# A change to a kernel

A Trainium2 kernel in Tile. Each change is traced through the code before it is run; then its result is given, and at the end why.

## The inputs

From the reference program:

~~~python
kernel_name = 'mk_adaln_attn_ffn_d1_seqx_r4_3b4c06'
~~~

The reference program's inputs, by name, type and shape:

~~~text
x: float32 [32, 64, 1024]
itok_B_0_2: int32 [32]
itok_B_0_7: int32 [32]
L0_cond_W: float32 [1024, 1024]
L0_cond_lora_A: float32 [5, 1024, 32]
L0_cond_lora_B_w: float32 [1024, 32]
L0_attn_w_qkv: float32 [1536, 1024]
L0_attn_b_qkv: float32 [1536]
L0_attn_w_o: float32 [1024, 1024]
L0_attn_b_o: float32 [1024]
L0_cond2_W: float32 [1024, 1024]
L0_cond2_Wr: float32 [8, 1024]
L0_cond2_A: float32 [8, 16, 1024]
L0_cond2_B: float32 [8, 1024, 16]
L0_ffn_W_base: float32 [1024, 1024]
L0_ffn_b_base: float32 [1024]
L0_ffn_W_router: float32 [8, 1024]
L0_ffn_A: float32 [8, 16, 1024]
L0_ffn_B: float32 [8, 1024, 16]
~~~

## The kernel

This version passes the check below.

~~~python
import math
from contextlib import ExitStack
import numpy as np
import concourse.bacc as bacc
import concourse.bass as bass
import concourse.tile as tile
from concourse import mybir
from concourse._compat import with_exitstack
from concourse.bass_utils import run_bass_kernel_spmd
F32 = mybir.dt.float32
I32 = mybir.dt.int32
AF = mybir.ActivationFunctionType
ALU = mybir.AluOpType
AX = mybir.AxisListType
P = 128
D = 1024
KC = D // P
B, S = 32, 64
T = B * S
HD, NH, NKV = 32, 32, 8
E, R = 8, 16
NL, LR = 5, 32
TH = T // 2
BH = TH // S
NT = TH // P
NS = TH // 512
BS = 512 // S
WG = 256
NQ = D + 2 * NKV * HD
NF = D + E * R + E
SCALE = 1.0 / math.sqrt(HD)
_C = {}
_n = 0
for _name, _w in (
    ("ident", P),
    ("cos", S),
    ("sin", S),
    ("mask", S),
    ("parts", 2 * E),
    ("stack", P),
    ("em8", E),
    ("label", 1),
):
    _C[_name] = slice(_n, _n + _w)
    _n += _w
NCONST = _n
def constants():
    c = np.zeros((P, NCONST), np.float32)
    p = np.arange(P)
    c[:, _C["ident"]] = np.eye(P)
    inv = np.float32(1.0) / np.float32(10000.0) ** (np.arange(0, HD, 2, dtype=np.float32) / np.float32(HD))
    ang = np.arange(S, dtype=np.float32)[None, :] * inv.astype(np.float32)[(p % HD) // 2][:, None]
    c[:, _C["cos"]] = np.cos(ang)
    c[:, _C["sin"]] = np.sin(ang) * np.where(p % 2 == 0, -1.0, 1.0)[:, None]
    c[:, _C["mask"]] = np.where(np.arange(S)[None, :] <= (p % S)[:, None], 0.0, -1e20)
    c[:, _C["parts"]] = (p % 32)[:, None] == np.arange(2 * E)[None, :]
    c[:, _C["stack"]] = (p % LR)[:, None] == (p % LR)[None, :]
    c[:, _C["em8"]] = np.arange(E) - E
    c[:, _C["label"]] = (p // LR)[:, None]
    return c
@with_exitstack
def block_kernel(ctx: ExitStack, tc: tile.TileContext, a, out: bass.AP):
    nc = tc.nc
    PSUM = bass.MemoryType.PSUM
    const = ctx.enter_context(tc.tile_pool(name="const", bufs=1))
    xp = ctx.enter_context(tc.tile_pool(name="xp", bufs=1))
    wp = ctx.enter_context(tc.tile_pool(name="wp", bufs=2))
    scratch = ctx.enter_context(tc.tile_pool(name="scratch", bufs=1, space=bass.MemoryType.DRAM))
    tp = ctx.enter_context(tc.tile_pool(name="tp", bufs=11))
    sm = ctx.enter_context(tc.tile_pool(name="sm", bufs=4))
    psum = ctx.enter_context(tc.tile_pool(name="psum", bufs=5, space=PSUM))
    def ps_tile(name):
        return psum.tile([P, 512], F32, tag="ps", name=name)
    def group_bank(name):
        return psum.tile([P, 512], F32, tag="bank", name=name, bufs=3)
    def tmp(name):
        return tp.tile([P, 512], F32, tag="t", name=name)
    def small(name):
        return sm.tile([P, NT, E], F32, tag="small", name=name, bufs=12)
    def resident(name, shape):
        t = const.tile(shape, F32, tag=name, name=name)
        nc.sync.dma_start(t, a[name])
        return t
    cst = const.tile([P, NCONST], F32, tag="consts", name="consts")
    ident, parts = cst[:, _C["ident"]], cst[:, _C["parts"]]
    stack = cst[:, _C["stack"]]
    cos, sin = cst[:, _C["cos"]], cst[:, _C["sin"]]
    mask = cst[:, _C["mask"]]
    em8, labelc = cst[:, _C["em8"]], cst[:, _C["label"]]
    lab_i = const.tile([P, B], I32, tag="lab_i", name="lab_i")
    nc.gpsimd.dma_start(lab_i, a["labels"].partition_broadcast(P))
    lang_i = const.tile([P, B // 2], I32, tag="lang_i", name="lang_i")
    for j in range(2):
        nc.gpsimd.dma_start(lang_i[j * S : (j + 1) * S, :], a["langs"][j].partition_broadcast(S))
    def load_x(hf, then=None):
        t = [xp.tile([P, TH], F32, tag=f"x{kc}", name=f"x{kc}_{hf}") for kc in range(KC)]
        for kc in range(KC):
            nc.sync.dma_start(t[kc], a["xT"][kc, :, hf * TH : (hf + 1) * TH])
            if then is not None:
                then(kc)
        return t
    in_order = ctx.enter_context(ExitStack())
    in_order.enter_context(tc.manual_schedule(engines={mybir.EngineType.SP}))
    a1_first = wp.tile([P, KC, NL * LR], F32, tag="w", name="a1_0")
    nc.sync.dma_start(a1_first[:, :2], a["a1"][:, :2])
    x_first = load_x(0, lambda kc: kc == 0 and nc.sync.dma_start(a1_first[:, 2:], a["a1"][:, 2:]))
    nc.sync.dma_start(cst, a["consts"])
    biases = resident("biases", [P, 10 + 2 * KC])
    bqk, bo, bb = biases[:, 0:10], biases[:, 10 : 10 + KC], biases[:, 10 + KC :]
    bv = const.tile([P, NKV * HD], F32, tag="bv", name="bv")
    nc.gpsimd.dma_start(bv, a["bv"].partition_broadcast(P))
    lab = const.tile([P, B], F32, tag="lab", name="lab")
    nc.vector.tensor_copy(lab, lab_i)
    wrap = const.tile([P, B], F32, tag="wrap", name="wrap")
    nc.vector.tensor_scalar(wrap, lab, 0.0, float(NL), ALU.is_lt, ALU.mult)
    nc.vector.tensor_add(lab, lab, wrap)
    nc.vector.tensor_scalar(lab, lab, 0.0, float(NL - 1), ALU.max, ALU.min)
    pick = const.tile([P, B], F32, tag="pick", name="pick")
    nc.vector.tensor_scalar(pick, lab, labelc, 0.5, ALU.is_equal, ALU.mult)
    pick4 = const.tile([P, B], F32, tag="pick4", name="pick4")
    nc.vector.tensor_scalar(pick4, lab, float(NL - 1), 0.5, ALU.is_equal, ALU.mult)
    lang = const.tile([P, B // 2], F32, tag="lang", name="lang")
    nc.vector.tensor_copy(lang, lang_i)
    nc.vector.tensor_scalar(lang, lang, float(E), None, ALU.subtract)
    lbias = const.tile([P, B // 2, E], F32, tag="lbias", name="lbias")
    nc.vector.tensor_tensor(
        lbias,
        em8.unsqueeze(1).to_broadcast([P, B // 2, E]),
        lang.unsqueeze(2).to_broadcast([P, B // 2, E]),
        ALU.is_equal,
    )
    nc.vector.tensor_scalar(lbias, lbias, 5.0, None, ALU.mult)
    H = KC // 2
    def by_sequence(m):
        return m.rearrange("p (b t) -> p b t", t=S)
    def weight_sums(w, name, s=None):
        h = w.shape[1] // 2
        a11, a12 = w[:, :h, :P], w[:, h:, :P]
        a21, a22 = w[:, :h, P:], w[:, h:, P:]
        if s is None:
            s = wp.tile([P, 4, h, P], F32, tag="s", name=f"s_{name}")
        nc.gpsimd.tensor_add(s[:, 0], a21, a22)
        nc.gpsimd.tensor_sub(s[:, 1], s[:, 0], a11)
        nc.gpsimd.tensor_sub(s[:, 2], a11, a21)
        nc.gpsimd.tensor_sub(s[:, 3], a12, s[:, 1])
        return s
    def column_sums(t, b, cols):
        b11, b12, b21, b22 = b(0, 0), b(0, 1), b(1, 0), b(1, 1)
        t1, t2, t3, t4 = (cols(x) for x in t)
        nc.vector.tensor_sub(t1, b12, b11)
        nc.vector.tensor_sub(t2, b22, t1)
        nc.vector.tensor_sub(t3, b22, b12)
        nc.vector.tensor_sub(t4, b21, t2)
    class Columns:
        def __init__(self, b, n, h, tiles):
            self.b, self.n, self.h, self.tiles = b, n, h, tiles
        def make(self, kc):
            whole = len(self.b(kc, 0).shape) == 2
            column_sums(
                [t[kc] for t in self.tiles],
                lambda i, c: self.b(i * self.h + kc, c),
                lambda t: t[:, : self.n] if whole else by_sequence(t),
            )
        def __call__(self, j, kc):
            return self.tiles[j][kc][:, : self.n]
    def columns(name, pool, b, n, h=H):
        tiles = [pool.tile([P, h, 512], F32, tag=f"sum{j}", name=f"sum{j}_{name}") for j in range(4)]
        return Columns(b, n, h, [[t[:, kc, :] for kc in range(h)] for t in tiles])
    def all_column_sums(name, pool, b, n):
        t = columns(name, pool, b, n)
        for kc in range(H):
            t.make(kc)
        return t
    class Group:
        def __init__(self, name, w, s, t, out, extra=None, known=None, bank=group_bank, late=False):
            self.name, self.out, self.extra, self.known, self.late = name, out, extra, known, late
            self.n, self.b, self.new = t.n, t.b, bank
            h = self.h = w.shape[1] // 2
            self.weights = {"11": w[:, :h, :P], "12": w[:, h:, :P], "22": w[:, h:, P:]}
            for j in range(4):
                self.weights[f"s{j + 1}"] = s[:, j]
            self.t = t
        def right(self, x, kc):
            if x[0] == "t":
                return self.t(int(x[1]) - 1, kc)
            return self.b((int(x[0]) - 1) * self.h + kc, int(x[1]) - 1)
        def bank(self, x):
            return self.new(f"{self.name}_{x}")[:, : self.n]
        def sum(self, x):
            return tmp(f"{self.name}_{x}")[:, : self.n]
        tail = None
        def mult(self, ps, left, right, first=False):
            for kc in range(self.h):
                nc.tensor.matmul(
                    ps,
                    self.weights[left][:, kc, :],
                    self.right(right, kc),
                    start=first and kc == 0,
                    stop=kc == self.h - 1,
                    skip_group_check=True,
                )
            if self.tail is not None:
                lhs, rhs = self.tail(left, right)
                nc.tensor.matmul(ps, lhs, rhs, start=False, stop=True, skip_group_check=True)
        def more(self, ps, r, c):
            if self.extra is not None:
                for lhs, rhs in self.extra(r, c):
                    nc.tensor.matmul(ps, lhs, rhs, start=False, stop=True, skip_group_check=True)
        def tell(self, r, c, add):
            if self.known is not None:
                self.known(r, c, add)
        def p1(self):
            self.x, self.add10 = self.bank("x"), self.sum("p1")
            self.mult(self.x, "11", "11", True)
            nc.scalar.copy(self.add10, self.x)
            self.tell(1, 0, self.add10)
        def p6(self):
            self.y, self.add01 = self.bank("y"), self.sum("u1")
            self.mult(self.y, "s2", "t2", True)
            nc.vector.tensor_add(self.add01, self.y, self.add10)
            self.tell(0, 1, self.add01)
        def p5(self):
            self.z = self.bank("z")
            self.mult(self.z, "s1", "t1", True)
            if not self.late:
                self.more(self.z, 1, 1)
        def p7(self):
            self.mult(self.y, "s3", "t3")
            self.add11 = self.sum("u2")
            nc.vector.tensor_add(self.add11, self.y, self.add10)
            self.tell(1, 1, self.add11)
        def out11(self):
            self.out(1, 1, self.z, self.add11)
        def p2(self):
            self.mult(self.x, "12", "21")
            if not self.late:
                self.out00()
        def out00(self):
            self.more(self.x, 0, 0)
            self.out(0, 0, self.x, None)
        def p3(self):
            self.mult(self.z, "s4", "22")
            self.more(self.z, 0, 1)
            self.out(0, 1, self.z, self.add01)
        def p4(self):
            self.mult(self.y, "22", "t4")
            if not self.late:
                self.out10()
        def out10(self):
            self.more(self.y, 1, 0)
            self.out(1, 0, self.y, self.add10)
        def main(self):
            for step in (self.p1, self.p6, self.p5, self.p7, self.out11, self.p2, self.p3, self.p4):
                step()
        def early(self):
            for step in (self.p1, self.p2, self.p6, self.p5, self.p7, self.out11, self.p4, self.p3):
                step()
        def without_extra(self):
            for step in (self.p1, self.p6, self.p5, self.p7, self.p2, self.p4):
                step()
        def with_extra(self):
            self.more(self.z, 1, 1)
            self.out11()
            self.out00()
            self.p3()
            self.out10()
    class RankGroup(Group):
        def __init__(self, name, w, s, t, out, rank):
            super().__init__(name, w, s, t, out, late=True)
            self.rank = rank
        def rows(self, ps, r, c, at):
            lhs, rhs = self.rank(r, c, slice(at * LR, (at + 1) * LR))
            nc.tensor.matmul(ps, lhs, rhs, start=False, stop=True, skip_group_check=True)
        def together(self):
            for at, (ps, r, c) in enumerate(((self.x, 0, 0), (self.y, 1, 0), (self.z, 1, 1))):
                self.rows(ps, r, c, at)
            self.out11()
            self.out(0, 0, self.x, None)
        def p4(self):
            self.mult(self.y, "22", "t4")
            self.out(1, 0, self.y, self.add10)
        def p3(self):
            self.mult(self.z, "s4", "22")
            self.rows(self.z, 0, 1, 3)
            self.out(0, 1, self.z, self.add01)
        def main(self):
            for step in (self.p1, self.p6, self.p5, self.p7, self.p2, self.together, self.p4, self.p3):
                step()
    def load_w(from_, name):
        w = wp.tile([P, KC, WG], F32, tag="w", name=f"w_{name}")
        nc.sync.dma_start(w, from_)
        return w
    hp = ctx.enter_context(tc.tile_pool(name="hp", bufs=2))
    def ranks(hf, x, a1=None):
        if a1 is None:
            a1 = wp.tile([P, KC, NL * LR], F32, tag="w", name=f"a1_{hf}")
            nc.sync.dma_start(a1, a["a1"])
        low = hp.tile([P, TH], F32, tag="hw", name=f"low_{hf}")
        halves = [slice(s * 512, (s + 1) * 512) for s in range(NS)]
        hps = [ps_tile(f"h1_{hf}_{s}") for s in range(NS)]
        hps4 = [ps_tile(f"h14_{hf}_{s}") for s in range(NS)]
        for k4 in range(0, KC, 4):
            for kc in range(k4, k4 + 4):
                for s, cols in enumerate(halves):
                    nc.tensor.matmul(
                        hps[s], a1[:, kc, :P], x[kc][:, cols], start=(kc == 0), stop=(kc == KC - 1)
                    )
            for s, cols in enumerate(halves):
                for j in range(4):
                    nc.tensor.matmul(
                        hps4[s][j * LR : (j + 1) * LR],
                        a1[:, k4 + j, P:],
                        x[k4 + j][:, cols],
                        start=(k4 == 0),
                        stop=(k4 > 0),
                    )
        for s, cols in enumerate(halves):
            more = tmp(f"low4_{hf}_{s}")
            for d, ps, pk in ((low[:, cols], hps[s], pick), (more, hps4[s], pick4)):
                b0 = hf * BH + s * BS
                nc.vector.tensor_tensor(
                    by_sequence(d),
                    by_sequence(ps),
                    pk[:, b0 : b0 + BS].unsqueeze(2).to_broadcast([P, BS, S]),
                    ALU.mult,
                )
            nc.vector.tensor_add(more, low[:, cols], more)
            ps = ps_tile(f"low_{hf}_{s}")
            nc.tensor.matmul(ps, stack, more, start=True, stop=True)
            nc.scalar.copy(low[:, cols], ps)
        return low
    low_first = ranks(0, x_first, a1_first)
    cqkv = scratch.tile([P, KC, NQ], F32, tag="cqkv", name="cqkv")
    cffn = scratch.tile([P, KC, NF], F32, tag="cffn", name="cffn")
    b1q = const.tile([P, NQ], F32, tag="b1q", name="b1q")
    b1d = const.tile([P, 5, P], F32, tag="b1d", name="b1d")
    b2s = scratch.tile([P, NF], F32, tag="b2s", name="b2s")
    wos = scratch.tile([P, 8, 4, 2, P], F32, tag="wos", name="wos")
    def differences(dst, src, n):
        v = src[:, : n * 2 * P].rearrange("p (g r o) -> p g r o", r=2, o=P)
        nc.gpsimd.tensor_sub(dst, v[:, :, 0, :], v[:, :, 1, :])
    with tc.tile_pool(name="gen", bufs=1) as gen:
        def low_rows(name, low, right, n, dst):
            for at in range(0, n, 512):
                m = min(512, n - at)
                ps = ps_tile(f"{name}_{at}")
                for kc in range(KC):
                    nc.tensor.matmul(
                        ps[:, :m], low[:, kc, :], right[:, kc, at : at + m],
                        start=kc == 0, stop=kc == KC - 1,
                    )
                rows = tmp(f"{name}o_{at}")
                nc.scalar.copy(rows[:, :m], ps[:, :m])
                nc.scalar.dma_start(dst[:, at : at + m], rows[:, :m])
        def rank_rows(name, low, right, n, dst):
            for at in range(0, n, 512):
                ps = ps_tile(f"{name}_{at}")
                for n, kc in enumerate((0, 4, 1, 5, 2, 6, 3, 7)):
                    g = n % 4 * LR
                    nc.tensor.matmul(
                        ps[g : g + LR], low[:, kc, :], right[:, kc, at : at + 512],
                        start=n < 4, stop=n >= 4,
                    )
                rows = tmp(f"{name}o_{at}")
                nc.scalar.copy(rows, ps)
                ps = ps_tile(f"{name}s_{at}")
                nc.tensor.matmul(ps, stack, rows, start=True, stop=True)
                nc.scalar.copy(dst[:, at : at + 512], ps)
        def multiply(name, inner, right, n, dst, at, diagonal=False, more=None, first=None):
            h = n // 2
            def b(kc, c):
                return right[:, kc, c * h : (c + 1) * h]
            t = all_column_sums(name, gen, b, h)
            for g in range(4):
                w = first if g == 0 and first is not None else load_w(a[inner][g], f"{name}{g}")
                def out(r, c, ps, add, g=g):
                    o = tmp(f"{name}{g}{r}{c}")[:, :h]
                    if add is None:
                        nc.scalar.copy(o, ps)
                    else:
                        nc.vector.tensor_add(o, ps, add)
                    if diagonal and r == c:
                        d = o[:, g * P : (g + 1) * P]
                        nc.vector.tensor_add(d, d, ident)
                    nc.scalar.dma_start(dst[:, g + r * H, at + c * h : at + (c + 1) * h], o)
                group = Group(f"{name}{g}", w, weight_sums(w, f"{name}{g}"), t, out)
                if g == 0:
                    group.early()
                else:
                    group.main()
                if more is not None:
                    more(g, w)
        wq = gen.tile([P, KC, D], F32, tag="right", name="wq")
        wkv = gen.tile([P, KC, NQ - D], F32, tag="wkv", name="wkv")
        w3 = gen.tile([P, KC, D], F32, tag="right", name="w3")
        w3x = gen.tile([P, KC, NF - D], F32, tag="w3x", name="w3x")
        w = load_w(a["w1"][0], "cq0")
        b1 = gen.tile([P, KC, LR], F32, tag="b1", name="b1")
        nc.sync.dma_start(b1, a["b1"])
        for kc in (0, 4, 1, 5, 2, 6, 3, 7):
            nc.sync.dma_start(wq[:, kc, :], a["wqkv"][:, kc, :D])
        rank_rows("b1q", b1, wq, D, b1q)
        def load_kv(g, w):
            if g == 1:
                nc.sync.dma_start(wkv, a["wqkv"][:, :, D:])
        multiply("cq", "w1", wq, D, cqkv, 0, more=load_kv, first=w)
        rank_rows("b1kv", b1, wkv, NQ - D, b1q[:, D:])
        differences(b1d, b1q, 5)
        def load_w3(g, w):
            if g == 1:
                nc.sync.dma_start(w3, a["w3"][:, :, :D])
                nc.sync.dma_start(w3x, a["w3"][:, :, D:])
        multiply("ckv", "w1", wkv, NQ - D, cqkv, D, more=load_w3)
        b2 = gen.tile([P, KC, P], F32, tag="w_os", name="b2")
        nc.sync.dma_start(b2, a["b2"])
        low_rows("b2f", b2, w3, D, b2s)
        low_rows("b2x", b2, w3x, NF - D, b2s[:, D:])
        def narrow(g, w):
            for r in range(2):
                ps = ps_tile(f"cx{g}{r}")
                for kc in range(KC):
                    nc.tensor.matmul(
                        ps[:, : NF - D], w[:, kc, r * P : (r + 1) * P], w3x[:, kc, :],
                        start=kc == 0, stop=kc == KC - 1,
                    )
                o = tmp(f"cx{g}{r}")[:, : NF - D]
                nc.scalar.copy(o, ps[:, : NF - D])
                nc.scalar.dma_start(cffn[:, g + r * H, D:], o)
            for n in range(2 * g, 2 * g + 2):
                wo = gen.tile([P, H, WG], F32, tag="w_os", name=f"w_os{n}")
                nc.sync.dma_start(wo, a["wo"][n % 4, :, n // 4 * H : (n // 4 + 1) * H, :])
                s = gen.tile([P, 4, 2, P], F32, tag="s_os", name=f"s_os{n}")
                weight_sums(wo, None, s)
                nc.gpsimd.dma_start(wos[:, n], s)
        multiply("cf", "w2", w3, D, cffn, 0, diagonal=True, more=narrow)
    in_order.close()
    late = {}
    def load_late():
        late["logits"] = const.tile([P, KC, 32], F32, tag="wr", name="wr")
        nc.gpsimd.memset(late["logits"], 0.0)
        nc.sync.dma_start(late["logits"][:, :, :E], a["wr2"])
        nc.sync.dma_start(late["logits"][:, :, E : 2 * E], cffn[:, :, NF - E :])
    def gates_of(n, hf, lgv, more):
        nm = f"r{n}_{hf}"
        def wide(v):
            return v.unsqueeze(2).to_broadcast([P, NT, E])
        def one(name):
            return sm.tile([P, NT], F32, tag="one", name=f"{name}{nm}", bufs=10)
        em = em8.unsqueeze(1).to_broadcast([P, NT, E])
        l1 = small(f"l1{nm}")
        nc.vector.tensor_add(l1, lgv, more)
        def first_max(lv, k):
            m = one(f"m{k}")
            nc.vector.tensor_reduce(m, lv, AX.X, ALU.max)
            eq = small(f"eq{k}{nm}")
            nc.vector.tensor_tensor(eq, lv, wide(m), ALU.is_equal)
            nc.vector.tensor_mul(eq, eq, em)
            i = one(f"i{k}")
            nc.vector.tensor_reduce(i, eq, AX.X, ALU.min)
            oh = small(f"oh{k}{nm}")
            nc.vector.tensor_tensor(oh, em, wide(i), ALU.is_equal)
            return m, oh
        m1, oh1 = first_max(l1, 1)
        l2 = small(f"l2{nm}")
        nc.vector.scalar_tensor_tensor(l2, oh1, -3e38, l1, ALU.mult, ALU.add)
        m2, oh2 = first_max(l2, 2)
        e = one("e")
        nc.vector.tensor_sub(e, m2, m1)
        nc.scalar.activation(e, e, AF.Exp)
        g1 = one("g1")
        nc.vector.tensor_scalar(g1, e, 0.5, 0.5, ALU.mult, ALU.add)
        nc.vector.reciprocal(g1, g1)
        g2 = one("g2")
        nc.vector.tensor_mul(g2, g1, e)
        nc.vector.tensor_mul(oh1, oh1, wide(g1))
        nc.vector.tensor_mul(oh2, oh2, wide(g2))
        nc.vector.tensor_add(oh1, oh1, oh2)
        gates = late["pool"].tile([P, NT, E, R], F32, tag="gates", name=f"gates{nm}")
        nc.gpsimd.tensor_copy(gates, oh1.unsqueeze(3).to_broadcast([P, NT, E, R]))
        return gates
    def scaled(n, hf, h, gates):
        nm = f"r{n}_{hf}"
        both = hp.tile([P, TH], F32, tag="hw", name=f"hw{nm}")
        hw = [both[:, s * 512 : (s + 1) * 512] for s in range(NS)]
        for s in range(NS):
            gp = ps_tile(f"gp{nm}_{s}")
            for i in range(4):
                nc.tensor.transpose(
                    gp[:, i * P : (i + 1) * P],
                    gates[:, s * 4 + i, :, :].rearrange("p e r -> p (e r)"),
                    ident,
                )
            gs = tmp(f"gs{nm}_{s}")
            nc.scalar.copy(gs, gp)
            nc.vector.tensor_mul(hw[s], h[s], gs)
        return hw
    def scoped(name, bufs=1, side="left"):
        return pools.enter_context(tc.tile_pool(name=name, bufs=bufs, side=side, reuse_waits="tile"))
    for hf in range(2):
        x = x_first if hf == 0 else load_x(hf)
        def x_half(kc, c, x=x):
            return x[kc].rearrange("p (b c t) -> p b c t", c=2, t=S)[:, :, c, :]
        pools = ExitStack()
        act = scoped(f"act{hf}")
        ep = scoped(f"e{hf}", 8)
        attention, pools = pools, ExitStack()
        xt = all_column_sums(f"x{hf}", scoped(f"sums_x{hf}"), x_half, 512)
        low = low_first if hf == 0 else ranks(hf, x)
        def low_half(c, low=low):
            return low.rearrange("p (b c t) -> p b c t", c=2, t=S)[:, :, c, :]
        q = act.tile([P, 2, BH, 4, S], F32, tag="q", name=f"q_{hf}")
        k = act.tile([P, 2, BH, S], F32, tag="k", name=f"k_{hf}")
        v = act.tile([P, NT, NKV * HD], F32, tag="v", name=f"v_{hf}")
        def rope(oc, s, raw):
            bs = slice(s, BH, 2)
            dst = q[:, oc // 4, bs, oc % 4, :] if oc < KC else k[:, oc - KC, bs, :]
            c3 = cos.unsqueeze(1).to_broadcast([P, BS, S])
            s3 = sin.unsqueeze(1).to_broadcast([P, BS, S])
            t2 = tmp(f"t2_{hf}_{oc}_{s}")
            rv, t2v = by_sequence(raw), by_sequence(t2)
            nc.vector.stream_shuffle(t2, raw, [i ^ 1 for i in range(32)])
            nc.gpsimd.tensor_mul(rv, rv, c3)
            nc.vector.tensor_mul(t2v, t2v, s3)
            nc.vector.tensor_add(dst, rv, t2v)
        def qk_pair(g):
            w = load_w(cqkv[:, :, g * WG : (g + 1) * WG], f"qk{hf}{g}")
            def out(r, c, ps, add):
                oc = 2 * g + r
                raw = tmp(f"raw_{hf}_{oc}_{c}")
                bias = bqk[:, oc : oc + 1]
                if add is None:
                    nc.scalar.activation(raw, ps, AF.Identity, bias=bias)
                else:
                    nc.vector.scalar_tensor_tensor(raw, ps, bias, add, ALU.add, ALU.add)
                rope(oc, c, raw)
            def rank(r, c, rows):
                b = b1d[rows, g, :] if (r, c) == (0, 1) else b1q[rows, (2 * g + r) * P : (2 * g + r + 1) * P]
                return b, low_half(c)[rows]
            return RankGroup(f"qk{hf}{g}", w, weight_sums(w, f"qk{hf}{g}"), xt, out, rank)
        def v_tile(t):
            ps = ps_tile(f"v_{hf}_{t}")
            for kc in range(KC):
                nc.tensor.matmul(
                    ps[:, :WG], x[kc][:, t * P : (t + 1) * P], wv[:, kc, :], start=(kc == 0), stop=False
                )
            nc.tensor.matmul(
                ps[:, :WG], low[:LR, t * P : (t + 1) * P], b1q[:LR, 5 * WG :], start=False, stop=True
            )
            nc.vector.tensor_add(v[:, t, :], ps[:, :WG], bv)
        def scores(u):
            g, b0 = u // 4, u % 4 * 4
            sc = [ps_tile(f"sc_{hf}_{u}_{j}") for j in range(4)]
            for n in range(8):
                mp, b = n // 4, b0 + n % 4
                for j in range(4):
                    rows = slice(j * HD, (j + 1) * HD)
                    nc.tensor.matmul(
                        sc[j][:, n * S : (n + 1) * S],
                        q[rows, g, b, 2 * mp : 2 * mp + 2, :].rearrange("p m t -> p (m t)"),
                        k[rows, g, b, :],
                        start=True,
                        stop=True,
                    )
            return sc
        units = {}
        def per_key(v):
            return v.rearrange("p (n t) -> p n t", t=S)
        def wide(v):
            return v.unsqueeze(2).to_broadcast([P, 8, S])
        def masked(u):
            units[u] = []
            for j, sc in enumerate(scores(u)):
                e = ep.tile([P, 512], F32, tag="e", name=f"e_{hf}_{u}_{j}")
                nc.vector.tensor_add(
                    per_key(e), per_key(sc), mask.unsqueeze(1).to_broadcast([P, 8, S])
                )
                units[u].append(e)
        def maxima(u, js=range(4)):
            for j in js:
                ev = per_key(units[u][j])
                top = sm.tile([P, 8], F32, tag="top", name=f"top_{hf}_{u}_{j}", bufs=6)
                nc.vector.tensor_reduce(top, ev, AX.X, ALU.max)
                nc.gpsimd.tensor_sub(ev, ev, wide(top))
        def normalised(u):
            for e in units[u]:
                nc.scalar.activation(e, e, AF.Exp, scale=SCALE)
            for two in range(2):
                tot = sm.tile([P, 2, 8], F32, tag="tot", name=f"tot_{hf}_{u}_{two}", bufs=4)
                es = [per_key(e) for e in units[u][2 * two : 2 * two + 2]]
                for i in range(2):
                    nc.vector.tensor_reduce(tot[:, i], es[i], AX.X, ALU.add)
                nc.vector.reciprocal(tot, tot)
                for i in range(2):
                    nc.gpsimd.tensor_mul(es[i], es[i], wide(tot[:, i]))
        def turned(u):
            turned = []
            for j, e in enumerate(units.pop(u)):
                pt = ps_tile(f"pt_{hf}_{u}_{j}")
                for n in range(4):
                    nc.tensor.transpose(pt[:, n * P : (n + 1) * P], e[:, n * P : (n + 1) * P], ident)
                ws = wsp.tile([P, 512], F32, tag="ws", name=f"ws_{hf}_{u}_{j}")
                nc.scalar.copy(ws, pt)
                turned.append(ws)
            return turned
        def values(u, turned):
            g, b0 = u // 4, u % 4 * 4
            av = [ps_tile(f"av_{hf}_{u}_{b}") for b in range(2)]
            for i in range(2):
                for j in range(4):
                    for b in range(2):
                        rows, head = slice(b * S, (b + 1) * S), 4 * g + j
                        nc.tensor.matmul(
                            av[b][j * HD : (j + 1) * HD, i * 256 : (i + 1) * 256],
                            v[rows, b0 // 2 + i, head * HD : (head + 1) * HD],
                            turned[j][rows].rearrange("p (m i q) -> p i m q", m=2, i=2)[:, i],
                            start=True,
                            stop=True,
                        )
            for b in range(2):
                nc.scalar.copy(
                    q[:, g, b0 + b : b0 + 4 : 2, :, :],
                    av[b].rearrange("p (i m t) -> p i m t", i=2, t=S),
                )
        for g in (4, 0, 1, 2):
            qk_pair(g).main()
        if hf == 0:
            load_late()
        def o_columns(G):
            return lambda kc, c: q[:, G, c::2, kc, :]
        def o_load(G, p):
            nm = f"o{hf}{G}{p}"
            w = wp.tile([P, 2, H, WG], F32, tag="w", name=f"w_{nm}")
            s = wp.tile([P, 2, 4, 2, P], F32, tag="s", name=f"s_{nm}")
            for i in range(2):
                nc.sync.dma_start(w[:, i], a["wo"][2 * p + i, :, G * H : (G + 1) * H, :])
                nc.sync.dma_start(s[:, i], wos[:, 4 * G + 2 * p + i])
            return w, s
        def o_sums(G, tiles, u0, u1):
            b0, b1 = 2 * (u0 % 4), 2 * (u1 - 1) % 8 + 2
            def b(i, c, kcs):
                return q[:, G, 2 * b0 + c : 2 * b1 : 2, 2 * i + kcs.start : 2 * i + kcs.stop, :]
            for kcs in [slice(0, 2)] if not isinstance(tiles[0], list) else [slice(0, 1), slice(1, 2)]:
                def cols(t):
                    if isinstance(t, list):
                        return by_sequence(t[kcs.start]).unsqueeze(2)[:, b0:b1]
                    return t.rearrange("p k (b t) -> p b k t", t=S)[:, b0:b1]
                column_sums(tiles, lambda i, c: b(i, c, kcs), cols)
        def o_pairs(G, p, ws, t, banks):
            nm = f"o{hf}{G}{p}"
            w, s = ws
            def group(i):
                g = 2 * p + i
                def known(r, c, add):
                    xo = x_half(g + r * H, c)
                    nc.gpsimd.tensor_add(xo, xo, by_sequence(add))
                def out_o(r, c, ps, add):
                    xo = x_half(g + r * H, c)
                    if G == 0:
                        bias = bo[:, g + r * H : g + r * H + 1]
                        nc.vector.scalar_tensor_tensor(xo, by_sequence(ps), bias, xo, ALU.add, ALU.add)
                    else:
                        nc.vector.tensor_add(xo, by_sequence(ps), xo)
                return Group(f"{nm}{i}", w[:, i], s[:, i], t, out_o, None, known, banks[i])
            return [group(i) for i in range(2)]
        with tc.manual_schedule():
            g = qk_pair(3)
            wv = load_w(cqkv[:, :, 5 * WG :], f"v{hf}")
            g.p1()
            masked(0)
            g.p6()
            maxima(0)
            g.p5()
            g.p7()
            g.p2()
            g.together()
            g.p4()
            normalised(0)
            g.p3()
            pools.close()
            wsp = scoped(f"ws{hf}", 4)
            sums = scoped(f"sums_o{hf}")
            t0 = [sums.tile([P, 2, 512], F32, tag=f"sum{j}", name=f"sum{j}_o{hf}0") for j in range(4)]
            masked(1)
            v_tile(0)
            maxima(1)
            for u, first, second in ((0, 1, 2), (1, 3, 4), (2, 5, 6), (3, 7, None)):
                ws = turned(u)
                v_tile(first)
                normalised(u + 1)
                masked(u + 2)
                if second is not None:
                    v_tile(second)
                maxima(u + 2)
                values(u, ws)
                o_sums(0, t0, u, u + 1)
                if u == 0:
                    wo0 = o_load(0, 0)
            wo1 = o_load(0, 1)
            ot = Columns(o_columns(0), 512, 2, [[t[:, kc, :] for kc in range(2)] for t in t0])
            pairs = o_pairs(0, 0, wo0, ot, (group_bank, group_bank))
            pairs += o_pairs(0, 1, wo1, ot, (group_bank, group_bank))
            for u in range(4, 8):
                o = pairs[u - 4]
                ws = turned(u)
                o.p1()
                if u < 7:
                    normalised(u + 1)
                if u < 6:
                    masked(u + 2)
                o.p6()
                o.p5()
                o.p2()
                o.p7()
                if u < 6:
                    maxima(u + 2, range(2))
                if u == 6:
                    wo0 = o_load(1, 0)
                if u == 7:
                    t1 = [
                        [ep.tile([P, 512], F32, tag="e", name=f"sumo{hf}{j}{kc}") for kc in range(2)]
                        for j in range(4)
                    ]
                    o_sums(1, t1, 4, 7)
                values(u, ws)
                o.out11()
                o.p4()
                if u < 6:
                    maxima(u + 2, range(2, 4))
                o.p3()
            o_sums(1, t1, 7, 8)
            ot = Columns(o_columns(1), 512, 2, t1)
            wo1 = o_load(1, 1)
            pairs = o_pairs(1, 0, wo0, ot, (group_bank, ps_tile))
            pools.close()
            xt = columns(f"y{hf}", scoped(f"sums_y{hf}", side="right"), x_half, 512)
            for p in range(2):
                for step in ("p1", "p6", "p5", "p7", "p2", "p4", "out11", "p3"):
                    for o in pairs:
                        getattr(o, step)()
                    if p == 1 and step in ("p5", "p2"):
                        xt.make(("p5", "p2").index(step))
                pairs = o_pairs(1, 1, wo1, ot, (group_bank, ps_tile))
            attention.close()
        late["pool"] = fp = scoped(f"ffn{hf}", side="right")
        b2f = fp.tile([P, NF], F32, tag="b2f", name=f"b2f_{hf}")
        nc.sync.dma_start(b2f, b2s)
        b3 = fp.tile([P, D], F32, tag="b3", name=f"b3_{hf}")
        nc.sync.dma_start(b3, a["b3"])
        bd = fp.tile([P, 2, P], F32, tag="bd", name=f"bd_{hf}")
        bs = fp.tile([P, 4, 3, P], F32, tag="bs", name=f"bs_{hf}")
        th = fp.tile([P, 4, 512], F32, tag="th", name=f"th_{hf}")
        for kc in range(2, H):
            xt.make(kc)
        lg = ps_tile(f"lg_{hf}")
        for c in range(2):
            rows = ps_tile(f"lgrows_{hf}_{c}")
            for kc in range(KC):
                at = kc % 4 * 32
                nc.tensor.matmul(
                    rows[at : at + 32],
                    late["logits"][:, kc, :],
                    x_half(kc, c),
                    start=(kc < 4),
                    stop=(kc >= 4),
                )
            rs = tmp(f"lgs_{hf}_{c}")
            nc.scalar.copy(rs, rows)
            for i in range(4):
                t = 4 * c + i
                nc.tensor.matmul(
                    lg[:, t * 2 * E : (t + 1) * 2 * E],
                    rs[:, i * P : (i + 1) * P],
                    parts,
                    start=True,
                    stop=True,
                )
        lgv = lg[:, : NT * 2 * E].rearrange("p (t n e) -> p t n e", n=2, e=E)
        lg3 = small(f"lg3_{hf}")
        nc.vector.tensor_copy(lg3, lgv[:, :, 1, :])
        gates2 = gates_of("2", hf, lgv[:, :, 0, :], lbias[:, hf * NT : (hf + 1) * NT, :])
        w = wp.tile([P, KC, WG], F32, tag="w", name=f"w_h{hf}")
        nc.sync.dma_start(w[:, :, :P], a["a2"])
        nc.sync.dma_start(w[:, :, P:], cffn[:, :, D : D + P])
        h = {}
        def out_h(r, c, ps, add):
            h[r, c] = tmp(f"h{hf}{r}{c}")
            if add is None:
                nc.scalar.copy(h[r, c], ps)
            else:
                nc.vector.tensor_add(h[r, c], ps, add)
        Group(f"h{hf}", w, weight_sums(w, f"h{hf}"), xt, out_h).early()
        b2v, b3v = (b[:, :D].rearrange("p (g r o) -> p g r o", r=2, o=P) for b in (b2f, b3))
        for i, b in enumerate((b2v, b3v)):
            nc.gpsimd.tensor_sub(bd[:, i], b[:, 0, 0], b[:, 0, 1])
        nc.gpsimd.tensor_add(bs[:, 0], b2v[:, 1:, 1], b3v[:, 1:, 1])
        nc.gpsimd.tensor_sub(bs[:, 1], bs[:, 0], b2v[:, 1:, 0])
        nc.gpsimd.tensor_sub(bs[:, 2], b2v[:, 1:, 0], b2v[:, 1:, 1])
        nc.gpsimd.tensor_sub(bs[:, 3], b3v[:, 1:, 0], bs[:, 1])
        def ffn_pair(g):
            w = load_w(cffn[:, :, g * WG : (g + 1) * WG], f"f{hf}{g}")
            def out_f(r, c, ps, add):
                oc = 2 * g + r
                o = tmp(f"o_{hf}_{oc}_{c}")
                if add is None:
                    nc.scalar.activation(o, ps, AF.Identity, bias=bb[:, oc : oc + 1])
                else:
                    nc.vector.scalar_tensor_tensor(o, ps, bb[:, oc : oc + 1], add, ALU.add, ALU.add)
                nc.scalar.dma_start(out[oc, :, hf, c, :], o)
            def extra(r, c):
                if (r, c) == (0, 1):
                    return [(bd[:, 0], hw2[1]), (bd[:, 1], hw3[1])]
                return [(b2v[:, 0, r], hw2[c]), (b3v[:, 0, r], hw3[c])]
            def tail(left, right):
                lhs = {"11": b2v[:, g, 0], "12": b3v[:, g, 0], "22": b3v[:, g, 1]}
                rhs = {"11": hw2[0], "21": hw3[0], "22": hw3[1]}
                return (
                    bs[:, int(left[1]) - 1, g - 1] if left[0] == "s" else lhs[left],
                    th[:, int(right[1]) - 1] if right[0] == "t" else rhs[right],
                )
            s = weight_sums(w, f"f{hf}{g}")
            if g == 0:
                return Group(f"f{hf}{g}", w, s, xt, out_f, extra, late=True)
            group = Group(f"f{hf}{g}", w, s, xt, out_f)
            group.tail = tail
            return group
        hw2 = scaled("2", hf, [h[0, c] for c in range(2)], gates2)
        ps = ps_tile(f"lgx_{hf}")
        for t in range(NT):
            nc.tensor.matmul(
                ps[:, t * E : (t + 1) * E],
                hw2[t // 4][:, t % 4 * P : (t % 4 + 1) * P],
                b2f[:, NF - E :],
                start=True,
                stop=True,
            )
        gates3 = gates_of("3", hf, ps[:, : NT * E].rearrange("p (t e) -> p t e", e=E), lg3)
        for c in range(2):
            ps = ps_tile(f"hx_{hf}_{c}")
            nc.tensor.matmul(ps, b2f[:, D : D + P], hw2[c], start=True, stop=True)
            nc.vector.tensor_add(h[1, c], h[1, c], ps)
        first = ffn_pair(0)
        first.without_extra()
        hw3 = scaled("3", hf, [h[1, c] for c in range(2)], gates3)
        first.with_extra()
        column_sums([th[:, j] for j in range(4)], lambda i, c: (hw2, hw3)[i][c], lambda t: t)
        for g in range(1, 4):
            ffn_pair(g).main()
        pools.close()
def _paired(w):
    return w.reshape(KC, P, 2, 4, P).transpose(3, 1, 0, 2, 4).reshape(4, P, KC, 2 * P)
def _chunked(w):
    return w.reshape(KC, P, -1).transpose(1, 0, 2)
def _by_member(w):
    s = w.shape[1:]
    return w.reshape(2, 4, 4, HD, *s).swapaxes(1, 2).reshape(-1, *s)
def kernel(
    x,
    itok_B_0_2,
    itok_B_0_7,
    L0_cond_W,
    L0_cond_lora_A,
    L0_cond_lora_B_w,
    L0_attn_w_qkv,
    L0_attn_b_qkv,
    L0_attn_w_o,
    L0_attn_b_o,
    L0_cond2_W,
    L0_cond2_Wr,
    L0_cond2_A,
    L0_cond2_B,
    L0_ffn_W_base,
    L0_ffn_b_base,
    L0_ffn_W_router,
    L0_ffn_A,
    L0_ffn_B,
):
    n = np.asarray
    wqkv, bqkv = n(L0_attn_w_qkv), n(L0_attn_b_qkv)
    rows = [_by_member(wqkv[:D]), wqkv[D:]]
    bias = np.concatenate([_by_member(bqkv[:D]), bqkv[D : D + 256], n(L0_attn_b_o), n(L0_ffn_b_base)])
    arrays = {
        "consts": constants(),
        "labels": n(itok_B_0_2),
        "langs": n(itok_B_0_7).reshape(2, 4, 2, 2).transpose(2, 0, 3, 1).reshape(2, B // 2),
        "xT": n(x).reshape(T, D).T.reshape(KC, P, T),
        "w1": _paired(n(L0_cond_W)),
        "a1": _chunked(n(L0_cond_lora_A).transpose(1, 0, 2).reshape(D, NL * LR)),
        "b1": _chunked(n(L0_cond_lora_B_w)),
        "wqkv": _chunked(np.concatenate(rows).T),
        "bv": bqkv[D + 256 :],
        "biases": bias.reshape(-1, P).T,
        "wo": _paired(_by_member(n(L0_attn_w_o).T)),
        "w2": _paired(n(L0_cond2_W)),
        "wr2": _chunked(n(L0_cond2_Wr).T),
        "a2": _chunked(n(L0_cond2_A).reshape(E * R, D).T),
        "b2": _chunked(n(L0_cond2_B).transpose(1, 0, 2).reshape(D, E * R)),
        "w3": _chunked(
            np.concatenate(
                [n(L0_ffn_W_base), n(L0_ffn_A).reshape(E * R, D), n(L0_ffn_W_router)]
            ).T
        ),
        "b3": n(L0_ffn_B).transpose(0, 2, 1).reshape(E * R, D),
    }
    arrays = {f"in_{name}": np.ascontiguousarray(v) for name, v in arrays.items()}
    nc = bacc.Bacc("TRN2", target_bir_lowering=False, num_devices=1)
    aps = {
        name[3:]: nc.dram_tensor(name, v.shape, mybir.dt.from_np(v.dtype), kind="ExternalInput").ap()
        for name, v in arrays.items()
    }
    out = nc.dram_tensor("outT", (KC, P, 2, 2, 512), F32, kind="ExternalOutput").ap()
    with tile.TileContext(nc) as tc:
        block_kernel(tc, aps, out)
    r = run_bass_kernel_spmd(nc, [arrays], core_ids=[0])
    o = n(r.results[0]["outT"]).reshape(D, 2, 2, BS, S)
    return np.ascontiguousarray(o.transpose(1, 3, 2, 4, 0)).reshape(B, S, D)
~~~

## The check

Each version is built for the chip and then run in the instruction-level simulator with its race detector on. The run must end, and the outputs must be finite and agree with the reference within bounds. A version can fail by a data race, a semaphore race, a deadlock, NaN or inf, wrong values, a read of memory that it has not written, or a refusal by the build. The simulator fills memory that was never written with NaN and refuses most reads of bytes that still belong to an earlier tile. Tile gives a tile its slot at its first write; tiles of one tag take their slots in the order in which the code first writes them, while other ready work may be reordered; a deadlock over slots is found when the kernel is built. The race detector takes semaphore waits and drains, with what follows from them, as order. Queue order serves between TensorE's matmuls and transposes, except in the row-tile case below; on another engine it does not order a compute instruction's write after an earlier compute instruction's read, whatever the distance. It also counts as data races, when nothing orders them, two engines on one PSUM bank and 32-partition quadrant, reads included; two matmuls from different row tiles of one tiling mode into one bank and quadrant; and two Pool instructions in which different Q7 cores both read or both write the same 16 partitions, the cores being counted from each operand's start partition. A wait on an engine's compute instruction covers its earlier compute instructions. Most reads of SBUF or PSUM bytes last written under another tensor's name are refused, padding included.

## Change 1, to the kernel above

~~~diff
--- before.py
+++ after.py
@@ -103,7 +103,7 @@
     in_order.enter_context(tc.manual_schedule(engines={mybir.EngineType.SP}))
     a1_first = wp.tile([P, KC, NL * LR], F32, tag="w", name="a1_0")
     nc.sync.dma_start(a1_first[:, :2], a["a1"][:, :2])
-    x_first = load_x(0, lambda kc: kc == 0 and nc.sync.dma_start(a1_first[:, 2:], a["a1"][:, 2:]))
+    x_first = load_x(0, lambda kc: kc == 1 and nc.sync.dma_start(a1_first[:, 2:], a["a1"][:, 2:]))
     nc.sync.dma_start(cst, a["consts"])
     biases = resident("biases", [P, 10 + 2 * KC])
     bqk, bo, bb = biases[:, 0:10], biases[:, 10 : 10 + KC], biases[:, 10 + KC :]
@@ -521,7 +521,12 @@
             nc.vector.stream_shuffle(t2, raw, [i ^ 1 for i in range(32)])
             nc.gpsimd.tensor_mul(rv, rv, c3)
             nc.vector.tensor_mul(t2v, t2v, s3)
-            nc.vector.tensor_add(dst, rv, t2v)
+            rotated()
+            unfinished.append((dst, rv, t2v))
+        unfinished = []
+        def rotated():
+            while unfinished:
+                nc.vector.tensor_add(*unfinished.pop())
         def qk_pair(g):
             w = load_w(cqkv[:, :, g * WG : (g + 1) * WG], f"qk{hf}{g}")
             def out(r, c, ps, add):
@@ -537,16 +542,31 @@
                 b = b1d[rows, g, :] if (r, c) == (0, 1) else b1q[rows, (2 * g + r) * P : (2 * g + r + 1) * P]
                 return b, low_half(c)[rows]
             return RankGroup(f"qk{hf}{g}", w, weight_sums(w, f"qk{hf}{g}"), xt, out, rank)
-        def v_tile(t):
-            ps = ps_tile(f"v_{hf}_{t}")
+        begun = {}
+        def v_ranks(*ts):
+            for at, t in enumerate(ts):
+                begun[t] = group_bank(f"v_{hf}_{t}")[:, :WG]
+                rows = slice(at * LR, (at + 1) * LR)
+                nc.tensor.matmul(
+                    begun[t],
+                    low[rows, t * P : (t + 1) * P],
+                    b1q[rows, 5 * WG :],
+                    start=True,
+                    stop=False,
+                    skip_group_check=True,
+                )
+        def v_mult(t):
             for kc in range(KC):
                 nc.tensor.matmul(
-                    ps[:, :WG], x[kc][:, t * P : (t + 1) * P], wv[:, kc, :], start=(kc == 0), stop=False
+                    begun[t],
+                    x[kc][:, t * P : (t + 1) * P],
+                    wv[:, kc, :],
+                    start=False,
+                    stop=kc == KC - 1,
+                    skip_group_check=True,
                 )
-            nc.tensor.matmul(
-                ps[:, :WG], low[:LR, t * P : (t + 1) * P], b1q[:LR, 5 * WG :], start=False, stop=True
-            )
-            nc.vector.tensor_add(v[:, t, :], ps[:, :WG], bv)
+        def v_out(t):
+            nc.vector.tensor_add(v[:, t, :], begun.pop(t), bv)
         def scores(u):
             g, b0 = u // 4, u % 4 * 4
             sc = [ps_tile(f"sc_{hf}_{u}_{j}") for j in range(4)]
@@ -567,9 +587,9 @@
             return v.rearrange("p (n t) -> p n t", t=S)
         def wide(v):
             return v.unsqueeze(2).to_broadcast([P, 8, S])
-        def masked(u):
+        def masked(u, sc=None):
             units[u] = []
-            for j, sc in enumerate(scores(u)):
+            for j, sc in enumerate(sc or scores(u)):
                 e = ep.tile([P, 512], F32, tag="e", name=f"e_{hf}_{u}_{j}")
                 nc.vector.tensor_add(
                     per_key(e), per_key(sc), mask.unsqueeze(1).to_broadcast([P, 8, S])
@@ -621,7 +641,7 @@
                     q[:, g, b0 + b : b0 + 4 : 2, :, :],
                     av[b].rearrange("p (i m t) -> p i m t", i=2, t=S),
                 )
-        for g in (4, 0, 1, 2):
+        for g in (4, 0, 1):
             qk_pair(g).main()
         if hf == 0:
             load_late()
@@ -663,36 +683,49 @@
                 return Group(f"{nm}{i}", w[:, i], s[:, i], t, out_o, None, known, banks[i])
             return [group(i) for i in range(2)]
         with tc.manual_schedule():
-            g = qk_pair(3)
-            wv = load_w(cqkv[:, :, 5 * WG :], f"v{hf}")
-            g.p1()
-            masked(0)
-            g.p6()
-            maxima(0)
-            g.p5()
-            g.p7()
-            g.p2()
-            g.together()
-            g.p4()
-            normalised(0)
-            g.p3()
+            pair = qk_pair(2)
+            for u in range(2):
+                g = pair
+                g.p1()
+                masked(u)
+                g.p6()
+                maxima(u)
+                g.p5()
+                g.p7()
+                g.p2()
+                if u == 0:
+                    pair = qk_pair(3)
+                else:
+                    wv = load_w(cqkv[:, :, 5 * WG :], f"v{hf}")
+                g.together()
+                normalised(u)
+                g.p4()
+                g.p3()
+            v_ranks(0, 1)
+            v_mult(0)
+            rotated()
             pools.close()
             wsp = scoped(f"ws{hf}", 4)
             sums = scoped(f"sums_o{hf}")
             t0 = [sums.tile([P, 2, 512], F32, tag=f"sum{j}", name=f"sum{j}_o{hf}0") for j in range(4)]
-            masked(1)
-            v_tile(0)
-            maxima(1)
-            for u, first, second in ((0, 1, 2), (1, 3, 4), (2, 5, 6), (3, 7, None)):
+            v_out(0)
+            for u in range(4):
+                first, second = 2 * u + 1, 2 * u + 2
                 ws = turned(u)
-                v_tile(first)
-                normalised(u + 1)
+                if u > 0:
+                    normalised(u + 1)
+                v_mult(first)
+                v_out(first)
+                if u > 0:
+                    o_sums(0, t0, u - 1, u)
                 masked(u + 2)
-                if second is not None:
-                    v_tile(second)
+                if u < 3:
+                    v_ranks(second, second + 1)
+                    v_mult(second)
                 maxima(u + 2)
+                if u < 3:
+                    v_out(second)
                 values(u, ws)
-                o_sums(0, t0, u, u + 1)
                 if u == 0:
                     wo0 = o_load(0, 0)
             wo1 = o_load(0, 1)
@@ -703,11 +736,20 @@
                 o = pairs[u - 4]
                 ws = turned(u)
                 o.p1()
+                if u == 4:
+                    o_sums(0, t0, 3, 4)
                 if u < 7:
                     normalised(u + 1)
+                else:
+                    t1 = [
+                        [ep.tile([P, 512], F32, tag="e", name=f"sumo{hf}{j}{kc}") for kc in range(2)]
+                        for j in range(4)
+                    ]
+                    o_sums(1, t1, 4, 7)
+                sc = scores(u + 2) if u < 6 else None
+                o.p6()
                 if u < 6:
-                    masked(u + 2)
-                o.p6()
+                    masked(u + 2, sc)
                 o.p5()
                 o.p2()
                 o.p7()
@@ -715,12 +757,6 @@
                     maxima(u + 2, range(2))
                 if u == 6:
                     wo0 = o_load(1, 0)
-                if u == 7:
-                    t1 = [
-                        [ep.tile([P, 512], F32, tag="e", name=f"sumo{hf}{j}{kc}") for kc in range(2)]
-                        for j in range(4)
-                    ]
-                    o_sums(1, t1, 4, 7)
                 values(u, ws)
                 o.out11()
                 o.p4()
@@ -734,11 +770,11 @@
             pools.close()
             xt = columns(f"y{hf}", scoped(f"sums_y{hf}", side="right"), x_half, 512)
             for p in range(2):
-                for step in ("p1", "p6", "p5", "p7", "p2", "p4", "out11", "p3"):
+                for step in ("p1", "p6", "p5", "p7", "p2", "out11", "p4", "p3"):
                     for o in pairs:
                         getattr(o, step)()
-                    if p == 1 and step in ("p5", "p2"):
-                        xt.make(("p5", "p2").index(step))
+                    if p == 1 and step in ("p5", "out11"):
+                        xt.make(("p5", "out11").index(step))
                 pairs = o_pairs(1, 1, wo1, ot, (group_bank, ps_tile))
             attention.close()
         late["pool"] = fp = scoped(f"ffn{hf}", side="right")
~~~

### Trace

1. Hunks in order.
 - a1_first: the second DMA moves from `kc == 0` to `kc == 1`.
 - rope: the final add into `dst` (slices of `q` or `k`) is queued in `unfinished` and issued by `rotated()`.
 - v_tile splits into `v_ranks`, `v_mult` and `v_out`; the accumulator moves from tag "ps" to tag "bank" (3 slots).
 - `masked` takes optional scores.
 - Pairs before the manual schedule shrink to (4, 0, 1); pairs 2 and 3 run inside it, each with a unit's scores (0, 1).
 - v, `o_sums(0, …)` and `normalised` calls are re-timed in the u loops.
 - `t1` (tag "e") and `o_sums(1, t1, 4, 7)` move earlier at u = 7; the score matmuls for u + 2 go ahead of `o.p6()`.
 - The last loop swaps "p4" and "out11" and moves `xt.make(1)`.

2. a1_first. `a1_first[:, :2]` is loaded before x, and `[:, 2:]` after x chunk 1. Both finish in trace order before `ranks(0, …)`, whose matmuls carry Tile's waits. All eight chunks are still written. Nothing breaks.

3. Deferred rope add. Each `rope` now runs `rotated()` and then `unfinished.append((dst, rv, t2v))`. A call therefore flushes only its predecessor's add; its own stays pending until the next `rope` or an explicit `rotated()`. Which add is pending at each later read of q or k?
 - RankGroup.main emits outputs in this order: `out11` (1,1), then (0,0), then p4's (1,0), then p3's (0,1).
 - For pair 4 the last is oc = 8, c = 1, so `k[:, 0, 1::2, :]` is pending. Pair 0's first rope flushes it, before any scores.
 - For pair 0 the last is oc = 0, c = 1; pair 1's first rope flushes it.
 - For pair 1 the last is oc = 2, c = 1. Pending: `q[:, 0, 1::2, 2, :]`, that is group 0, odd b, member 2.

4. What follows pair 1? `load_late()` (memset and DMAs), function definitions, then `pair = qk_pair(2)`, which loads w and makes weight sums. In the loop with u = 0 come `g.p1()` and then `masked(u)`. Group.p1 is bank x, matmuls, `nc.scalar.copy(self.add10, self.x)` and `tell`, with `known` None. No `out`, hence no `rope` and no `rotated()`. The first rope of pair 2 sits in `g.together()`, which comes after `masked(0)`, p6, maxima, p5, p7 and p2.

5. Does `scores(0)` read the pending bytes? For u = 0, g = 0 and b0 = 0. With n from 0 to 7, `mp, b = n // 4, b0 + n % 4`. At n = 5, mp = 1 and b = 1, and the moving-out operand is `q[rows, 0, 1, 2:4, :]`. Member 2 at odd b is exactly the slice still queued; n = 7 (b = 3) reads it too. All four j read it on their 32 rows.
 - No earlier statement in hf = 0 writes `q[:, 0, 1::2, 2, :]`. Pair 1's other outputs cover oc = 2 with c = 0, and oc = 3 with both c. `values` writes come later.
 - Tile tracks accesses in trace order, so the add traced afterwards in pair 2's `together` becomes a write after that read; no wait can put it first.
 - q already has its slot from pair 0's adds, so the build has a tile to read from.

6. What do those bytes hold at hf = 0? `act0` is opened after the `gen` pool closed, on the same left side, after the same standing pools. `gen` held 32 KiB "right" tiles and others, so q's 32 KiB (2·16·4·64·4 bytes) plausibly sits on bytes last written under wq or w3. If so, the read is of another tensor's data; if not, of memory never written. The exact addresses are not shown, but both are an illegal read of bytes the tile has not written.

7. Does the later unit reading do the same? `masked(1)` comes in u = 1 after pair 2's ropes, which flushed the pair 1 slice; unit 1 uses group 0 only. Pair 3's last add is flushed by the explicit `rotated()` after `v_mult(0)`, before any group 1 scores. Only unit 0 is hit.

8. v accumulation. `v_ranks` opens a bank with `start=True` from rows 0–31 or 32–63, M = 128, so bits of all four quadrants are cleared, as the Trainium skill states for first_mm on PSUM. `v_mult` then adds eight K = 128 matmuls with start False. The two row-tile matmuls go to two different banks. Live banks: begun[0], begun[1]; then 1 is popped before `v_ranks(2, 3)`. At most two of three are held. Tiles 0..7 are each made once (u = 3: first = 7, second skipped). values(u) needs tiles 2u and 2u + 1: v_out(2u) comes from the preceding trip, v_out(2u + 1) from this one. Sound.

9. o_sums for G = 0: calls (0,1), (1,2), (2,3) at u = 1..3 and (3,4) at u = 4, after `values(3)` and before the first `p6`, which reads t2. `p1` reads q directly, not t0. Closed by the order `o.p1()`, `o_sums(0, t0, 3, 4)`, `o.p6()`.

10. t1 at u = 7: `turned(7)` has popped the last e tiles, so all eight "e" slots have their last reads traced earlier. `o_sums(1, t1, 4, 7)` gives b0 = 0, b1 = 12 % 8 + 2 = 6, covering units 4–6, whose values are written by u = 6. Good.

11. Tags: scores ahead of p6 hold four of five "ps" slots while p6 takes a "bank" slot; no ps tile is taken before `masked(u + 2, sc)`. Tag "t" holds two extra tiles for the queued add, around seven of eleven. "w": pair 3, wv, wo0 and wo1 each follow the last use of the slot two back. No slot cycle is seen, so the build should not stop on one.

12. The last loop: out11 reads z before p3 reuses it, p4 writes y after p7's read of it, and `xt.make(1)` reads chunks 1 and 5, finished in p = 0. No fault.

13. Ranking. The only fault found is the read in `scores(0)` of `q[:, 0, 1::2, 2, :]`, whose add is still in `unfinished`. It is certain on every schedule and is met in the first half, before any wrong value could reach the output. It should be refused as a read of unwritten or foreign bytes; NaN spreading through the scores is the lesser alternative.

Verdict before the run: it reads memory that it has not written, or goes out of bounds (chance of passing: 3 in 100).

### Result

The version read memory that it had not written, or went out of bounds.

~~~text
RuntimeError: Attempt to read data for sbuf tensor q_0_1215 (id: 191) accessed memory that's potentially conflicting with
  - w3_188 (line 395, id: 33)
~~~

## Trying a fix

Steps 3 to 6 found it: `q_0_1215` (id 191) is q of the first half, read by `scores(0)` over bytes of `w3_188` (id 33). A repair must run pair 1's queued add before that read; a flush after the early pairs keeps later deferrals.

~~~diff
--- before.py
+++ after.py
@@ -644,4 +644,5 @@
         for g in (4, 0, 1):
             qk_pair(g).main()
+        rotated()
         if hf == 0:
             load_late()
~~~

The add into `q[:, 0, 1::2, 2, :]` is now traced before `scores(0)`, so Tile makes the matmuls wait for it. Unit 1 needs only group 0, and the existing `rotated()` covers pair 3. No tile is added, and the two held "t" slots are freed earlier. The remaining risk is a fault hidden behind the first: the two banks opened by `v_ranks`, the earlier `t1`, or a wait on slots. Recounting these finds none, so a pass is likely. Chance of passing: 88 in 100.

The patched version passed the check.

The run confirms that the refused read is gone and that no second fault was hidden in the simulator; the patched version was not run on a chip. The patch cures the fault. It gives up the deferral of one add per half, pair 1's last; the other deferrals stay. `rotated()` between the first `g.p1()` and `masked(0)` would also close it by the code. No hunk of the change was tested alone.

## Why change 1 failed

The deciding rule, that a read must follow the write of its bytes, comes from the check and the message. Tile's waits follow program order, so they cannot pull a later add ahead of a matmul. Before the change, `rope` issued `nc.vector.tensor_add(dst, rv, t2v)` at once, ahead of the scores that read its bytes. By the code, a chip would compute those scores from stale data (not run).

The trace in hindsight. The forecast before the first run was right, by the real cause. Steps 3 to 5 decided it. Step 6 named wq or w3 as the likely last writer, though the two share the one slot of tag "right", so that of the two only w3 could be the last. Its "if not, of memory never written" also left out the other tiles of `gen`, such as `wkv`. It left addresses open; the message settles that it was w3.

One false wording, step 1: it lists as a change that the score matmuls for u + 2 go ahead of `o.p6()`. They already did, inside `masked(u + 2)`; what moved is the mask adds, which now follow `o.p6()`.

Another false wording, step 5: "the moving-out operand is `q[rows, 0, 1, 2:4, :]`". In `nc.tensor.matmul(sc…, q…, k…)` q is the second argument, the stationary operand, and k is the moving one; the overlap stands.

Step 11's "around seven of eleven" was an estimate. That the patched version passes settles, for the simulator, the doubts closed in steps 8 to 12.

To carry over. When a write is deferred to a queue that the next call flushes, find the entry still pending after each call, the last one of a loop included, and check that a flush stands before the first read of its bytes, especially where a consumer has been moved ahead of the next producer's flush.
